# A change to a kernel

A Trainium2 kernel in raw Bass. Each change is traced through the code before it is run; then its result is given, and at the end why.

## The inputs

From the reference program:

~~~python
kernel_name = 'mk_seq_postln_d1_jaxref_r4_88f30e'
~~~

The reference program's inputs, by name, type and shape:

~~~text
L0_attn_x: float32 [16, 512, 256]
L0_attn_qkv_w: float32 [768, 256]
L0_attn_proj_w: float32 [256, 256]
L0_attn_proj_b: float32 [256]
L0_attn_slopes: float32 [16]
L0_ffn_routing_W: float32 [8, 256]
L0_ffn_expert_bias: float32 [8]
L0_ffn_sW1: float32 [256, 128]
L0_ffn_sb1: float32 [128]
L0_ffn_sW2: float32 [128, 256]
L0_ffn_sb2: float32 [256]
L0_ffn_rW1: float32 [8, 256, 128]
L0_ffn_rb1: float32 [8, 128]
L0_ffn_rW2: float32 [8, 128, 256]
L0_ffn_rb2: float32 [8, 256]
~~~

## The kernel

This version passes the check below. Parts that the changes do not touch are left out, as marked.

~~~python
from contextlib import ExitStack
import numpy as np
import concourse.bass as bass
from concourse import mybir
ALU = mybir.AluOpType
ACT = mybir.ActivationFunctionType
F32 = mybir.dt.float32
BF16 = mybir.dt.bfloat16
F16 = mybir.dt.float16
F32R = mybir.dt.float32r
AX = mybir.AxisListType.X
NB, T, C = 16, 512, 256
H, D = 16, 16
E = 8
# ... lines 15 to 44 stand in the diff
def bank_uses():
# ... lines 46 to 52 stand in the diff
def build(nc, A, out):
    with ExitStack() as ctx:
        _build(nc, ctx, A, out)
def _build(nc, ctx, A, out):
    def sb(name, shape, dt=F32):
        return ctx.enter_context(nc.sbuf_tensor(name, shape, dt))
    def ps(name, shape, dt=F32):
        return ctx.enter_context(nc.psum_tensor(name, shape, dt))
    def dr(name, shape, dt):
# ... lines 62 to 69 stand in the diff
    wqkv = sb("wqkv", [128, 2, 768])
    wp = sb("wp", [128, 4, C])
    w1 = [sb(f"w1_{i}", [128, 9, 2, 128]) for i in range(2)]
    w2 = sb("w2", [128, 9, C])
    rw = sb("rw", [128, 2, 32])
    b1 = sb("b1", [128, 9])
    ebb = sb("ebb", [128, 4, E])
    sb2 = sb("sb2", [128, C])
    rb2 = sb("rb2", [E, C])
# ... lines 79 to 96 stand in the diff
    sc = sb("sc", [128, 2, 16])
    scr = sb("scr", [128, 2, 16])
    z = sb("z", [128, 4, C])
    x1 = [sb(f"x1_{i}", [128, 4, C]) for i in range(2)]
    x1T = [sb(f"x1T_{i}", [128, 2, T]) for i in range(2)]
# ... lines 102 to 110 left out
    th = sb("th", [128, T])
    cf = sb("cf", [128, 2, T])
    zb = sb("zb", [128, T])
    hs = [sb(f"hs{i}", [128, T]) for i in range(2)]
    pS = [ps(f"pS{i}", [128, T]) for i in range(2)]
    pT = [ps(f"pT{i}", [128, T]) for i in range(2)]
# ... lines 117 to 142 stand in the diff
    s_th, s_a, s_hs, s_z2, s_o = (sem(n) for n in ("s_th", "s_a", "s_hs", "s_z2", "s_o"))
    G = bank_uses()
    SETS = 5
    def R(i):
        return rr[:, i, :, :]
    def RB(i):
        return rm[:, i, :].rearrange("p (t a) -> p t a", a=1).broadcast_to([128, 4, E])
# ... lines 150 to 168 stand in the diff
            if b:
                e.wait_ge(s_x1, b)
            e.dma_start(z[:, :, :], A["x"][b].rearrange("(t p) c -> p t c", p=128)).then_inc(l_x, 16)
        def parts_out(b, i):
            half_, side = divmod(i, 2)
            hs_ = slice(half_ * 8, half_ * 8 + 8)
# ... lines 175 to 203 stand in the diff
            e.dma_start(d_sum[g % 2][:, :], pvs[16:128:32, g % SETS, :]).then_inc(sum_w[g % 2], 16)
        def sums_in(g):
# ... lines 206 to 212 left out
        def rec_rows(g):
            e.wait_ge(rec_w[g % 2], 16 * (g // 2 + 1))
            if g > 1:
                e.wait_ge(s_att, g - 1)
# ... lines 217 to 219 left out
        def comb_out(b):
            e.wait_ge(g_free, full("comb", 0, b))
            e.dma_start(d_comb, cT[:, :]).then_inc(comb_w, 16)
# ... lines 223 to 229 stand in the diff
        load_xT(0)
        e.dma_start(rope[:, 0, :], A["k_cos"]).then_inc(l_rope, 16)
        e.dma_start(rope[:, 1, :], A["k_sin"]).then_inc(l_rope, 16)
        e.dma_start(idf[:, :], A["k_idf"]).then_inc(l_id, 16)
        load_x(0)
        e.dma_start(wp[:, :, :], A["wp"]).then_inc(l_w, 16)
        for t_, e_ in stage:
            e.dma_start(t_.rearrange("p (e c n) -> p e c n", c=2, n=128), A["w1"][:, e_]).then_inc(l_w, 16)
        e.dma_start(w2[:, :, :], A["w2"]).then_inc(l_w, 16)
        e.dma_start(rw[:, :, :], A["rwT"]).then_inc(l_w, 16)
        e.dma_start(b1[:, :], A["b1"]).then_inc(l_w, 16)
        e.dma_start(sb2[:, :], A["sb2"].rearrange("(a c) -> a c", a=1).broadcast_to([128, C])).then_inc(l_w, 16)
        for t in range(4):
            e.dma_start(ebb[:, t, :], A["eb"].rearrange("(a c) -> a c", a=1).broadcast_to([128, E])).then_inc(l_w, 16)
# ... lines 244 to 252 stand in the diff
            if s > 16 and s % 16 == 3 and s <= NT + 3:
                m_rows_in((s - 3) // 16 - 1)
# ... lines 255 to 261 left out
                if (b := due(s, EVAC + 8 + 16 * g)) >= 0:
                    rec_rows(4 * b + g)
# ... lines 264 to 273 stand in the diff
                    assemble(2 * b + i)
            if (b := due(s, XT_LOAD)) > 0:
                load_xT(b)
            if (b := due(s, NORM1 + 1 - 64)) > 0:
                load_x(b)
            if (b := due(s, NORM2 + 1)) >= 0:
                e.wait_ge(s_o, b + 1)
                e.dma_start(out[b].rearrange("(t p) c -> p t c", p=128), x1[b % 2][:, :, :]).then_inc(out_w, 16)
# ... lines 282 to 310 stand in the diff
            e.wait_ge(s_exp, 4 * w + 4)
            e.wait_ge(g_free, full("v", 1, b))
            if kt == 0 and g > 0:
                e.wait_ge(s_ev, g)
            for hh in range(4):
                h = (g % 4) * 4 + hh
                last = e.matmul(pV[32 * hh:32 * hh + 32, :], vv[b % 2][:, kt, h, :], ee[:, w % 3, hh, :],
                                start=(kt == 0), stop=(kt == 3))
            last.then_inc(s_pv, 1)
# ... lines 320 to 352 stand in the diff
            if b == 0:
                e.wait_ge(l_id, 16)
            for t in range(4):
                last = e.transpose(pG[:, t * 128:t * 128 + 128], x1[b % 2][:, t, c * 128:c * 128 + 128], idf[:, :])
            last.then_inc(g_full, 1)
        def route(b):
            bank("route", 0, b)
            e.wait_ge(g_free, full("turn", 1, b))
            for n in range(4):
                for t in range(4):
                    last = e.matmul(pG[32 * t:32 * t + 32, 0:128], rw[:, n // 2, :],
                                    x1T[n % 2][:, n // 2, t * 128:t * 128 + 128], start=(n == 0), stop=(n == 3))
            last.then_inc(g_full, 1)
        def logits(b):
            bank("logits", 0, b)
            e.transpose(pG[:, 0:128], lgT[:, :], idf[:, :]).then_inc(g_full, 1)
        def comb(b):
            bank("comb", 0, b)
            e.wait_ge(s_comb, b + 1)
# ... lines 372 to 425 stand in the diff
            if (b := due(s, ROUTE)) >= 0:
                route(b)
            if (b := due(s, ROUTE + 1)) >= 0:
                logits(b)
# ... lines 430 to 437 stand in the diff
        def link(ins):
            nonlocal links
            links += 1
            ins.then_inc(s_link, 1)
# ... lines 442 to 456 stand in the diff
            e.transpose(mT[:, i, :], mp[:, i, :, :, :].rearrange("p h a t -> p (h a t)")).then_inc(s_mT, 1)
        def reciprocals(g):
# ... lines 459 to 461 left out
            e.reciprocal(scr[:, g % 2, :], sc[:, g % 2, :]).then_inc(s_rec, 1)
        def scale_att(g):
            e.wait_ge(rec_in[g % 2], 64 * (g // 2 + 1))
            e.tensor_tensor(pvs[:, g % SETS, :], pvs[:, g % SETS, :], rb[:, g % 2, :], ALU.mult).then_inc(s_att, 1)
        def shuffle(b, i):
            e.wait_ge(g_free, full("qk", i, b))
            if 4 * b + i:
                e.wait_ge(s_part, 4 * b + i)
            e.stream_shuffle(sh[:, :], raw[:, :], SWAP).then_inc(s_sh, 1)
        def rotate(i):
            e.wait_ge(s_sh, i + 1)
            if i == 0:
                e.wait_ge(l_rope, 32)
            link(e.tensor_tensor(raw[:, :], raw[:, :], rope[:, 0, :], ALU.mult))
# ... lines 476 to 489 stand in the diff
            e.wait_ge(g_full, full("proj", j, b))
            e.tensor_tensor(zz, pG[:, :], zz, ALU.add).then_inc(g_free, 1)
            e.wait_ge(g_free, full("proj", j, b))
            for t in (2 * j, 2 * j + 1):
                link(e.bn_stats(st[:, 0, t, :], z[:, t, :]))
        def variances(k):
# ... lines 496 to 499 left out
            e.tensor_scalar(ve[:, k, :], mv[:, k, :, 1], EPS, None, ALU.add).then_inc(s_ve, 1)
        def norm1(b):
# ... lines 502 to 506 left out
            for t in range(4):
                last = e.tensor_scalar(x1[b % 2][:, t, :], z[:, t, :], mv[:, 0, t, 0:1], rs[:, 0, t:t + 1],
# ... lines 509 to 544 left out
        def top(b, n):
            src = (7, 11)[n]
# ... lines 547 to 559 left out
            linked()
            if n == 0:
                link(e.scalar_tensor_tensor(R(11), R(8), -1e30, R(7), ALU.mult, ALU.add))
# ... lines 563 to 583 stand in the diff
            e.wait_ge(s_x1b, b + 1)
            e.tensor_tensor(xx, pD[j][:, :, :].rearrange("p t c -> p (t c)"), xx, ALU.add).then_inc(s_z2, 1)
            e.wait_ge(s_z2, 2 * b + j + 1)
            for t in (2 * j, 2 * j + 1):
                link(e.bn_stats(st[:, 1, t, :], x1[b % 2][:, t, :]))
        def norm2(b):
            e.wait_ge(s_pow, pows(b, 1))
            for t in range(4):
# ... lines 592 to 639 stand in the diff
            for c in range(2):
                if (b := due(s, TURN[c] + 1)) >= 0:
# ... lines 642 to 644 left out
            for g in range(4):
                if (b := due(s, EVAC + 5 + 16 * g)) >= 0:
                    reciprocals(4 * b + g)
# ... lines 648 to 654 stand in the diff
            if (b := due(s, NORM1)) >= 0:
                norm1(b)
            for part in range(2):
                if (b := due(s, SOFTPLUS + part)) >= 0:
                    softplus(b, part)
            for n in range(2):
# ... lines 661 to 667 stand in the diff
            if (b := due(s, NORM2)) >= 0:
# ... lines 669 to 684 stand in the diff
            w, hh = u // 4, u % 4
            e.wait_ge(s_t, u + 1)
# ... lines 687 to 694 stand in the diff
                e.wait_ge(g_full, full("proj", 1, (g - SETS) // 4))
            e.copy(pvs[:, g % SETS, :], pV[:, :]).then_inc(s_ev, 1)
        def qk(b, i):
            e.wait_ge(g_full, full("qk", i, b))
            if 4 * b + i:
                e.wait_ge(s_part, 4 * b + i)
            e.copy(raw[:, :], pG[:, :]).then_inc(g_free, 1)
        def v(b, j):
            e.wait_ge(g_full, full("v", j, b))
            if b == 0:
                e.wait_ge(s_set, 1)
            if b > 1:
                e.wait_ge(s_pv, 16 * (b - 1))
            e.copy(vv[b % 2][:, 2 * j:2 * j + 2, :, 0:16],
                   pG[:, :].rearrange("p (k h d) -> p k h d", k=2, h=H)).then_inc(g_free, 1)
# ... lines 710 to 717 left out
        def comb(b):
# ... lines 719 to 721 left out
            e.copy(cT[:, :], pG[0:E, 0:T]).then_inc(g_free, 1)
        def up(b, x):
            n = 9 * b + x
            e.wait_ge(g_full, full("up", x, b))
            if n > 0:
                e.wait_ge(s_hs, n)
            if n == 0:
                e.wait_ge(s_w1, 1)
            e.activation(zb[:, :], pG[:, :], ACT.Identity, bias=b1[:, x:x + 1]).then_inc(g_free, 1)
            e.wait_ge(g_free, full("up", x, b))
# ... lines 732 to 744 stand in the diff
            for g in range(4):
# ... lines 746 to 755 stand in the diff
                    turn_high(b, c)
            if (b := due(s, ROUTE)) >= 0:
                route(b)
            if (b := due(s, ROUTE + 3)) >= 0:
                e.wait_ge(s_lg, b + 1)
                e.activation(R(3), R(2), ACT.Exp).then_inc(s_u, 1)
# ... lines 762 to 768 stand in the diff
        ropes = 0
        def rotate(n):
            nonlocal ropes
            def step(out_, a, b_, op):
                nonlocal ropes
                ropes += 1
                e.tensor_tensor(out_, a, b_, op).then_inc(s_rope, 1)
            e.wait_ge(s_sh, n + 1)
# ... lines 777 to 795 stand in the diff
                if b == 0:
                    e.wait_ge(l_w, 224)
                for t in range(4):
                    last = e.tensor_tensor(x1[b % 2][:, t, :], x1[b % 2][:, t, :], sb2[:, :], ALU.add)
                last.then_inc(s_x1b, 1)
            if (b := due(s, SOFTPLUS + 2)) >= 0:
# ... lines 802 to 811 stand in the diff
    f = np.float32
    t = {}
    inv = (f(1.0) / (f(10000.0) ** (np.arange(0, D, 2, dtype=f) / f(D)))).astype(f)
    fr = (np.arange(T, dtype=f)[:, None] * inv[None, :]).astype(f)
    row = np.arange(128) % D
# ... lines 817 to 833 stand in the diff
def kernel(**inputs):
# ... lines 835 to 839 left out
    wp = np.zeros((4, 4, 32, C), np.float32)
# ... lines 841 to 843 left out
    w1 = np.concatenate([i["L0_ffn_sW1"][None], i["L0_ffn_rW1"]])
# ... lines 845 to 864 left out
~~~

## The check

Each version is built for the chip and then run in the instruction-level simulator with its race detector on. The run must end, and the outputs must be finite and agree with the reference within bounds. A version can fail by a data race, a semaphore race, a deadlock, NaN or inf, wrong values, a read of memory that it has not written, or a refusal by the build. The simulator fills memory that was never written with NaN and refuses most reads of bytes that still belong to an earlier tile.

## Change 1, to the kernel above

~~~diff
--- before.py
+++ after.py
@@ -15,30 +15,29 @@
 NT = NB * 64
 LAG = 29
 PVLAG = 5
-ROWS = 116
 EPS = 1e-5
-QPART = (0, 0, 1, 1, 0, 2)
-KPART = (0, 1, 0, 1, 2, 0)
+NBOUND = 7
 SWAP = [(i // 16) * 16 + (i % 16 + 8) % 16 for i in range(32)]
-QK = (-62, -53, -44, -34)
-V = (-13, -11)
-ASSEMBLE = (-24, -2)
-XT_LOAD = -73
+QK = ((-56, -55), (-40, -39), (-24, -23), (-8, -7))
+V = ((-36, -35), (-20, -19))
+XT_LOAD = -70
+ASSEMBLE = (-29, 6)
 EVAC = 46
-PROJ = (105, 107)
-NORM1 = 110
-TURN = (112, 114)
-ROUTE = 116
-UP = (119, 134, 138, 143, 147, 152, 156, 161, 165)
-SOFTPLUS = 120
-TOP2 = 126
-COMB = 129
-NORM2 = 172
-FIRST, LAST = -73, NT + 112
-BANK = ([(("qk", i), QK[i]) for i in range(4)] + [(("v", j), V[j]) for j in range(2)]
-        + [(("proj", j), PROJ[j]) for j in range(2)] + [(("turn", c), TURN[c]) for c in range(2)]
+PROJ = ((107, 107, 108, 108), (109, 109, 111, 111))
+NORM1 = 113
+TURN = (115, 116)
+ROUTE = 117
+UP = ((120, 120), (137, 137), (141, 141), (145, 145), (149, 149), (153, 153), (157, 157), (161, 161), (165, 165))
+DOWN = 3
+SOFTPLUS = 121
+TOP2 = 128
+COMB = 131
+NORM2 = 174
+FIRST, LAST = -57, NT + 114
+BANK = ([(("qk", i), QK[i][0]) for i in range(4)] + [(("v", j), V[j][0]) for j in range(2)]
+        + [(("proj", j), PROJ[j][0]) for j in range(2)] + [(("turn", c), TURN[c]) for c in range(2)]
         + [(("route", 0), ROUTE), (("logits", 0), ROUTE + 1), (("comb", 0), COMB)]
-        + [(("up", e), UP[e]) for e in range(9)])
+        + [(("up", e), UP[e][0]) for e in range(9)])
 def due(s, at):
     b, r = divmod(s - at, 64)
     return b if r == 0 and 0 <= b < NB else -1
@@ -46,7 +45,7 @@
     order = [(job, due(s, at)) for s in range(FIRST, LAST) for job, at in BANK if due(s, at) >= 0]
     return {use: n for n, use in enumerate(order)}
 def pows(b, k):
-    order = [(b_, k_) for s in range(FIRST, LAST) for k_, at in ((0, PROJ[1] + 1), (1, UP[8] + 5)) if (b_ := due(s, at)) >= 0]
+    order = [(b_, k_) for s in range(FIRST, LAST) for k_, at in ((0, PROJ[1][-1] + 1), (1, NORM2 - 1)) if (b_ := due(s, at)) >= 0]
     return order.index((b, k)) + 1
 def downs(n):
     return 10 * (n // 9) + n % 9 + 1
@@ -62,8 +61,8 @@
         return nc.dram_tensor(name, shape, dt, kind="Internal").ap()
     def sem(name):
         return ctx.enter_context(nc.semaphore(name))
-    qa = [sb(f"qa{i}", [128, 8, T], BF16) for i in range(3)]
-    ka = [sb(f"ka{i}", [128, 8, T], BF16) for i in range(3)]
+    qa = [sb(f"qa{i}", [128, 4, T]) for i in range(3)]
+    ka = [sb(f"ka{i}", [128, 4, T]) for i in range(3)]
     ee = sb("ee", [128, 3, 4, T])
     vv = [sb(f"vv{i}", [128, 4, H, 32]) for i in range(2)]
     xT = sb("xT", [128, 2, T])
@@ -79,18 +78,18 @@
     rope = sb("rope", [128, 2, T])
     raw = sb("raw", [128, T])
     sh = sb("sh", [128, T])
-    parts = sb("parts", [128, 3, T], BF16)
+    parts = sb("parts", [128, 2, T])
     idf = sb("idf", [128, 128])
-    tri = sb("tri", [128, 2, 128], BF16)
-    mA = sb("mA", [128, 2, H, 128], F16)
-    mB = sb("mB", [128, H, 128], F16)
+    tri = sb("tri", [128, 4, 128], BF16)
+    msk = sb("msk", [128, 2, 64], BF16)
+    mAB = sb("mAB", [128, 2, 8, 64], BF16)
     sl = sb("sl", [128, H])
-    slp = sb("slp", [128, 2, H])
-    slq = sb("slq", [128, 2, H], F16)
+    slb = sb("slb", [128, H], BF16)
+    slp = sb("slp", [128, 7, H])
     slc = sb("slc", [128, 1])
     negm = sb("negm", [128, 2, 4, 4])
-    mp = sb("mp", [128, 2, 4, 2, 4], BF16)
-    mT = sb("mT", [128, 2, 32], BF16)
+    mp = sb("mp", [128, 2, 4, 2, 4])
+    mT = sb("mT", [128, 2, 32])
     lgT = sb("lgT", [128, 128])
     pvs = sb("pvs", [128, 5, T])
     rb = sb("rb", [128, 2, T])
@@ -117,26 +116,26 @@
     pV = ps("pV", [128, T])
     pG = ps("pG", [128, T])
     pD = [ps(f"pD{i}", [128, 2, C]) for i in range(2)]
-    d_part = [dr(f"d_part{i}", [2, 3, H, D, T], BF16) for i in range(2)]
-    d_bias = dr("d_bias", [2, 3, 3, H, T], BF16)
-    d_m = dr("d_m", [2, 4, 4, 2, 4, 32], BF16)
+    d_part = [dr(f"d_part{i}", [2, 2, H, D, T], F32) for i in range(2)]
+    d_bias = [dr("d_qbias", [2 * NBOUND, H, T], F32), dr("d_kbias", [2 * NBOUND + 2, H, T], F32)]
+    d_m = dr("d_m", [2, 4, 4, 2, 4, 32], F32)
     d_sum = [dr(f"d_sum{i}", [4, T], F32) for i in range(2)]
     d_comb = dr("d_comb", [E, T], F32)
     d_rec = [dr(f"d_rec{i}", [4, T], F32) for i in range(2)]
-    hot, pos, pv_ = ee[:, 0, 1, 0:H], ee[:, 0, 0, 0:384], ee[:, 1, 0, 0:384]
-    pb = cf[:, :, :].rearrange("p a t -> p (a t)").bitcast(BF16)[:, 0:1536].rearrange("p (a t) -> p a t", a=3)
+    hot = ee[:, 1, 0, 0:H]
+    pos = ee[:, 0, :, :].rearrange("p a t -> p (a t)")[:, 0:30 * 64].rearrange("p (r e) -> p r e", e=64)
     stage = ((x1[0][:, :, :].rearrange("p t c -> p (t c)"), slice(0, 4)),
              (x1[1][:, :, :].rearrange("p t c -> p (t c)"), slice(4, 8)), (th[:, 0:C], slice(8, 9)))
-    l_qkv, l_xT, l_rope, l_sl, l_pos, l_ind, l_id, l_x, l_w = (
-        sem(n) for n in ("l_qkv", "l_xT", "l_rope", "l_sl", "l_pos", "l_ind", "l_id", "l_x", "l_w"))
+    l_qkv, l_xT, l_rope, l_sl, l_pos, l_id, l_x, l_w = (
+        sem(n) for n in ("l_qkv", "l_xT", "l_rope", "l_sl", "l_pos", "l_id", "l_x", "l_w"))
     b_w, comb_w, out_w, p_w = sem("b_w"), sem("comb_w"), sem("out_w"), sem("p_w")
     qk_in = [sem(f"qk_in{i}") for i in range(3)]
     m_w, m_in, sum_w, sum_in, rec_w, rec_in, cf_in = (
         [sem(f"{n}{i}") for i in range(2)] for n in ("m_w", "m_in", "sum_w", "sum_in", "rec_w", "rec_in", "cf_in"))
     s_s, s_max, s_t, s_exp, s_pv, s_ev = (sem(n) for n in ("s_s", "s_max", "s_t", "s_exp", "s_pv", "s_ev"))
     g_full, g_free, s_d = sem("g_full"), sem("g_free"), sem("s_d")
-    s_link, s_set, s_bias, s_mA, s_w1, s_rb2 = (
-        sem(n) for n in ("s_link", "s_set", "s_bias", "s_mA", "s_w1", "s_rb2"))
+    s_link, s_set, s_bias, s_slope, s_qscale, s_w1, s_w2 = (
+        sem(n) for n in ("s_link", "s_set", "s_bias", "s_slope", "s_qscale", "s_w1", "s_w2"))
     s_mT, s_sh, s_rec, s_att, s_rope, s_part = (sem(n) for n in ("s_mT", "s_sh", "s_rec", "s_att", "s_rope", "s_part"))
     s_ve, s_pow, s_x1, s_x1T, s_x1b = (sem(n) for n in ("s_ve", "s_pow", "s_x1", "s_x1T", "s_x1b"))
     s_lg, s_u, s_sp, s_act, s_comb = (sem(n) for n in ("s_lg", "s_u", "s_sp", "s_act", "s_comb"))
@@ -150,19 +149,20 @@
     def full(job, i, b):
         return G[(job, i), b] + 1
     def units_in(unit):
-        return 16 * 14 * (unit // 3 + 1)
+        return 16 * 16 * (unit // 3 + 1)
     block = ctx.enter_context(nc.Block())
     @block.sync
     def _(e):
         def bias_rows(u):
             hs_ = slice((u % 2) * 8, (u % 2) * 8 + 8)
-            e.dma_start(ka[u % 3][96:105, :, :],
-                        d_bias[0].rearrange("r p h t -> (r p) h t")[:, hs_, :]).then_inc(qk_in[u % 3], 16)
-            e.dma_start(qa[u % 3][105:114, :, :],
-                        d_bias[1].rearrange("r p h t -> (r p) h t")[:, hs_, :]).then_inc(qk_in[u % 3], 16)
+            for dst, src in ((qa[u % 3], d_bias[0]), (ka[u % 3], d_bias[1])):
+                for half_ in range(2):
+                    r0 = 64 * half_ + 48
+                    e.dma_start(dst[r0:r0 + (14 if src is d_bias[0] else 16), :, :],
+                                src[:, hs_].rearrange("r (a c) t -> c r a t", c=2)[half_]).then_inc(qk_in[u % 3], 16)
         def load_xT(b):
             if b:
-                e.wait_ge(g_full, full("v", 1, b - 1))
+                e.wait_ge(g_full, full("qk", 3, b - 1))
             e.dma_start(xT[:, :, :], A["xT"].rearrange("(c p) n -> p c n", p=128)[:, :, b * T:(b + 1) * T]
                         ).then_inc(l_xT, 16)
         def load_x(b):
@@ -175,29 +175,33 @@
             e.wait_ge(s_part, 4 * b + i + 1)
             if b > 1:
                 e.wait_ge(qk_in[(2 * (b - 2) + half_) % 3], units_in(2 * (b - 2) + half_))
-            for p in range(3):
-                e.dma_start(d_part[b % 2][side, p, hs_].rearrange("h d t -> (h d) t"), parts[:, p, :]).then_inc(p_w, 16)
+            e.dma_start(d_part[b % 2][side].rearrange("p h d t -> h d p t")[hs_].rearrange("h d p t -> (h d) p t"),
+                        parts[:, :, :]).then_inc(p_w, 16)
         def assemble(u):
             if u > 2:
                 e.wait_ge(s_t, 32 * (u - 2))
             if u == 0:
-                e.wait_ge(b_w, 48)
+                e.wait_ge(b_w, 32)
             bias_rows(u)
             hs_ = slice((u % 2) * 8, (u % 2) * 8 + 8)
-            e.wait_ge(p_w, 48 * (2 * u + 2))
+            e.wait_ge(p_w, 16 * (2 * u + 2))
             for side in range(2):
                 dst = (qa, ka)[side][u % 3]
-                for n, p in enumerate((QPART, KPART)[side]):
-                    e.dma_start(dst[16 * n:16 * n + 16, :, :],
-                                d_part[u // 2 % 2][side, p, hs_].rearrange("h d t -> d h t")).then_inc(qk_in[u % 3], 16)
+                for n, p in enumerate(((0, 0, 1), (0, 1, 0))[side]):
+                    for half_ in range(2):
+                        r0 = 64 * half_ + 16 * n
+                        e.dma_start(dst[r0:r0 + 16, :, :],
+                                    d_part[u // 2 % 2][side, p, hs_].rearrange("(a c) d t -> c d a t", c=2)[half_]
+                                    ).then_inc(qk_in[u % 3], 16)
         def m_out(g):
             e.wait_ge(s_mT, g + 1)
             e.dma_start(d_m[g % 2].rearrange("a h p t i -> (a h p t) i"), mT[:, g % 2, :]).then_inc(m_w[g % 2], 16)
         def m_rows_in(g):
-            i, u, h0 = g % 2, g // 2, (g % 2) * 4
+            i, u = g % 2, g // 2
             e.wait_ge(m_w[i], 16 * (g // 2 + 1))
             for j in range(4):
-                e.dma_start(qa[u % 3][114:116, h0 + j, :].rearrange("p (t a i) -> p t a i", t=4, a=4),
+                r0 = 64 * (j % 2) + 62
+                e.dma_start(qa[u % 3][r0:r0 + 2, 2 * i + j // 2, :].rearrange("p (t a i) -> p t a i", t=4, a=4),
                             d_m[i][:, j].rearrange("a p t i -> p t a i")).then_inc(m_in[i], 16)
         def sums_out(g):
             e.wait_ge(s_ev, g + 1)
@@ -223,7 +227,7 @@
         def cf_load(b, x):
             n = 8 * b + x - 1
             if n > 1:
-                e.wait_ge(s_a, 9 * ((n - 2) // 8) + (n - 2) % 8 + 2)
+                e.wait_ge(s_a, n - 1)
             e.wait_ge(comb_w, 16 * (b + 1))
             e.dma_start(cf[:, x % 2, :], d_comb[x - 1:x].broadcast_to([128, T])).then_inc(cf_in[x % 2], 16)
         e.dma_start(wqkv[:, :, :], A["qkv_wT"].rearrange("(c p) n -> p c n", p=128)).then_inc(l_qkv, 16)
@@ -244,9 +248,8 @@
         e.dma_start(rb2[:, :], A["rb2"]).then_inc(l_w, 16)
         e.dma_start(wkey[:, :, :], A["k_key"]).then_inc(l_w, 16)
         e.wait_ge(s_bias, 1)
-        for p in range(3):
-            e.dma_start(d_bias[:, :, p].rearrange("s r h (c e) -> (h c) (s r) e", c=8),
-                        pb[:, p, 0:384].rearrange("p (k e) -> p k e", k=6)).then_inc(b_w, 16)
+        e.dma_start(d_bias[0].rearrange("r h (c e) -> (h c) r e", c=8), pos[:, 0:14, :]).then_inc(b_w, 16)
+        e.dma_start(d_bias[1].rearrange("r h (c e) -> (h c) r e", c=8), pos[:, 14:30, :]).then_inc(b_w, 16)
         for s in range(FIRST, LAST):
             if s > 16 and s % 16 == 1 and s <= NT + 1:
                 m_out((s - 1) // 16 - 1)
@@ -264,10 +267,10 @@
             if (b := due(s, COMB + 1)) >= 0:
                 comb_out(b)
             for x in range(1, 9):
-                if (b := due(s, COMB + 3 if x < 3 else UP[x - 2] + 2)) >= 0:
+                if (b := due(s, COMB + 3 if x < 3 else UP[x - 2][-1] + 2)) >= 0:
                     cf_load(b, x)
             for i in range(4):
-                if (b := due(s, QK[i] + 6)) >= 0:
+                if (b := due(s, QK[i][-1] + 6)) >= 0:
                     parts_out(b, i)
             for i in range(2):
                 if (b := due(s, ASSEMBLE[i])) >= 0:
@@ -282,29 +285,38 @@
         e.wait_ge(out_w, 16 * NB)
     @block.tensor
     def _(e):
-        def scores(s):
-            u, h, t = s // 32, (s // 4) % 16, s % 4
-            qs = slice(t * 128, t * 128 + 128)
+        def score_wait(s):
+            u = s // 32
             e.wait_ge(qk_in[u % 3], units_in(u))
-            if s == 0:
-                e.wait_ge(l_ind, 96)
-                e.wait_ge(s_set, 1)
             if s > 1:
                 e.wait_ge(s_max, s - 1)
-            e.matmul(pS[s % 2][:, :], qa[u % 3][0:114, h % 8, qs], ka[u % 3][0:114, h % 8, :], start=True, stop=False)
-            e.matmul(pS[s % 2][:, qs], tri[:, 1, :], mB[:, h, :], start=False, stop=True).then_inc(s_s, 1)
-        def turned_scores(u):
-            g, kt, hh = u // 16, (u % 16) // 4, u % 4
-            un, h = u // 32, (g % 4) * 4 + hh
-            ks = slice(kt * 128, kt * 128 + 128)
+        def score_rows(s):
+            u, i, t, hh = s // 32, (s // 8) % 4, (s % 8) // 2, s % 2
+            r = slice(64 * hh, 64 * hh + 62)
+            e.matmul(pS[s % 2][:, :], qa[u % 3][r, i, t * 128:t * 128 + 128].bitcast(F32R),
+                     ka[u % 3][r, i, :].bitcast(F32R), start=True, stop=False)
+        def score_block(s, a):
+            i, t, hh = (s // 8) % 8, (s % 8) // 2, s % 2
+            r, c0 = slice(64 * hh, 64 * hh + 64), t * 128 + 64 * a
+            last = e.matmul(pS[s % 2][:, c0:c0 + 64], tri[r, a, :], mAB[r, 1, i, :], start=False, stop=(a == 1))
+            if a == 1:
+                last.then_inc(s_s, 1)
+        def turned_wait(u):
+            g = u // 16
             e.wait_ge(m_in[g % 2], 64 * (g // 2 + 1))
-            if u == 0:
-                e.wait_ge(s_mA, 1)
             if u > 1:
                 e.wait_ge(s_exp, u - 1)
-            e.matmul(pT[u % 2][:, :], ka[un % 3][0:ROWS, h % 8, ks], qa[un % 3][0:ROWS, h % 8, :], start=True, stop=False)
-            e.matmul(pT[u % 2][:, ks], tri[:, 0, :], mA[:, 0, h, :], start=False, stop=False)
-            e.matmul(pT[u % 2][:, ks], tri[:, 0, :], mA[:, 1, h, :], start=False, stop=True).then_inc(s_t, 1)
+        def turned_rows(u):
+            un, kt, i, hh = u // 32, (u % 16) // 4, (u // 16 % 2) * 2 + (u % 4) // 2, u % 2
+            r = slice(64 * hh, 64 * hh + 64)
+            e.matmul(pT[u % 2][:, :], ka[un % 3][r, i, kt * 128:kt * 128 + 128].bitcast(F32R),
+                     qa[un % 3][r, i, :].bitcast(F32R), start=True, stop=False)
+        def turned_block(u, a):
+            kt, i, hh = (u % 16) // 4, (u // 16 % 4) * 2 + (u % 4) // 2, u % 2
+            r, c0 = slice(64 * hh, 64 * hh + 64), kt * 128 + 64 * a
+            last = e.matmul(pT[u % 2][:, c0:c0 + 64], tri[r, 2 + a, :], mAB[r, 0, i, :], start=False, stop=(a == 1))
+            if a == 1:
+                last.then_inc(s_t, 1)
         def weighted_values(w):
             g, kt = w // 4, w % 4
             b = g // 4
@@ -320,33 +332,38 @@
         def bank(job, i, b):
             if G[(job, i), b]:
                 e.wait_ge(g_free, G[(job, i), b])
-        def qk(b, i):
+        def qk(b, i, c):
             half_, side = divmod(i, 2)
             col = side * 256 + half_ * 128
-            bank("qk", i, b)
-            e.wait_ge(l_xT, 16 * (b + 1))
-            if b == 0:
-                e.wait_ge(l_qkv, 16)
-            e.matmul(pG[:, :], wqkv[:, 0, col:col + 128], xT[:, 0, :], start=True, stop=False)
-            e.matmul(pG[:, :], wqkv[:, 1, col:col + 128], xT[:, 1, :], start=False, stop=True).then_inc(g_full, 1)
-        def v(b, j):
-            bank("v", j, b)
-            for t in range(2):
-                for c in range(2):
-                    last = e.matmul(pG[:, t * C:(t + 1) * C], xT[:, c, (2 * j + t) * 128:(2 * j + t + 1) * 128],
-                                    wqkv[:, c, 512:768], start=(c == 0), stop=(c == 1))
-            last.then_inc(g_full, 1)
-        def proj(b, j):
-            bank("proj", j, b)
-            e.wait_ge(s_att, 4 * b + 4)
-            if b == 0:
-                e.wait_ge(l_w, 224)
-            for t in range(2):
-                for g in range(4):
-                    last = e.matmul(pG[:, t * C:(t + 1) * C],
-                                    pvs[:, (4 * b + g) % SETS, (2 * j + t) * 128:(2 * j + t + 1) * 128],
-                                    wp[:, g, :], start=(g == 0), stop=(g == 3))
-            last.then_inc(g_full, 1)
+            if c == 0:
+                bank("qk", i, b)
+                e.wait_ge(l_xT, 16 * (b + 1))
+                if b == 0:
+                    e.wait_ge(s_qscale, 1)
+            last = e.matmul(pG[:, :], wqkv[:, c, col:col + 128], xT[:, c, :], start=(c == 0), stop=(c == 1))
+            if c == 1:
+                last.then_inc(g_full, 1)
+        def v(b, j, t):
+            if t == 0:
+                bank("v", j, b)
+            for c in range(2):
+                last = e.matmul(pG[:, t * C:(t + 1) * C], xT[:, c, (2 * j + t) * 128:(2 * j + t + 1) * 128],
+                                wqkv[:, c, 512:768], start=(c == 0), stop=(c == 1))
+            if t == 1:
+                last.then_inc(g_full, 1)
+        def proj(b, j, n):
+            if n == 0:
+                bank("proj", j, b)
+                e.wait_ge(s_att, 4 * b + 4)
+                if b == 0:
+                    e.wait_ge(l_w, 224)
+            t = n // 2
+            for g in (2 * (n % 2), 2 * (n % 2) + 1):
+                last = e.matmul(pG[:, t * C:(t + 1) * C],
+                                pvs[:, (4 * b + g) % SETS, (2 * j + t) * 128:(2 * j + t + 1) * 128],
+                                wp[:, g, :], start=(g == 0), stop=(g == 3))
+            if n == 3:
+                last.then_inc(g_full, 1)
         def turn(b, c):
             bank("turn", c, b)
             e.wait_ge(s_x1, b + 1)
@@ -372,54 +389,73 @@
             for t in range(4):
                 last = e.transpose(pG[0:E, t * 128:t * 128 + 128], R(10)[:, t, :], idf[:, :])
             last.then_inc(g_full, 1)
-        def up(b, x):
-            bank("up", x, b)
-            e.wait_ge(g_free, full("turn", 1, b))
-            if b == 0:
-                e.wait_ge(s_w1, 1)
-            for c in range(2):
-                for k, (i, j) in enumerate(((0, 0), (0, 1), (1, 0))):
-                    last = e.matmul(pG[:, :], w1[i][:, x, c, :].bitcast(F32R), x1T[j][:, c, :].bitcast(F32R),
-                                    start=(c == 0 and k == 0), stop=(c == 1 and k == 2))
-            last.then_inc(g_full, 1)
-        def down(b, x):
+        def up(b, x, c):
+            if c == 0:
+                bank("up", x, b)
+                e.wait_ge(g_free, full("turn", 1, b))
+                if b == 0:
+                    e.wait_ge(s_w1, 1)
+            for k, (i, j) in enumerate(((0, 0), (0, 1), (1, 0))):
+                last = e.matmul(pG[:, :], w1[i][:, x, c, :].bitcast(F32R), x1T[j][:, c, :].bitcast(F32R),
+                                start=(c == 0 and k == 0), stop=(c == 1 and k == 2))
+            if c == 1:
+                last.then_inc(g_full, 1)
+        def down(b, x, half_):
             n = 9 * b + x
-            e.wait_ge(s_hs, n + 1)
-            if x == 0 and b > 0:
-                e.wait_ge(s_z2, 2 * b)
-            for t in range(4):
+            if half_ == 0:
+                e.wait_ge(s_hs, n + 1)
+                if n == 0:
+                    e.wait_ge(s_w2, 1)
+                if x == 0 and b > 0:
+                    e.wait_ge(s_z2, 2 * b)
+            for t in (2 * half_, 2 * half_ + 1):
                 last = e.matmul(pD[t // 2][:, t % 2, :], hs[n % 2][:, t * 128:t * 128 + 128], w2[:, x, :],
                                 start=(x == 0 and t % 2 == 0), stop=False, skip_group_check=True)
-            last.then_inc(s_d, 1)
+            if half_ == 1:
+                last.then_inc(s_d, 1)
         def down_bias(b):
-            if b == 0:
-                e.wait_ge(s_rb2, 1)
             for t in range(4):
                 last = e.matmul(pD[t // 2][:, t % 2, :], cT[:, t * 128:t * 128 + 128], rb2[:, :],
                                 start=False, stop=True, skip_group_check=True)
             last.then_inc(s_d, 1)
+        def step(s):
+            u = s - LAG
+            if 0 <= s < NT:
+                if s == 0:
+                    e.wait_ge(s_slope, 4)
+                score_wait(s)
+                score_rows(s)
+            if 0 <= u < NT:
+                turned_wait(u)
+                turned_rows(u)
+            for a in range(2):
+                if 0 <= s < NT:
+                    score_block(s, a)
+                if 0 <= u < NT:
+                    turned_block(u, a)
         for s in range(FIRST, LAST):
-            if 0 <= s < NT:
-                scores(s)
-            if 0 <= s - LAG < NT:
-                turned_scores(s - LAG)
+            step(s)
             w, r = divmod(s - LAG - PVLAG, 4)
             if r == 0 and 0 <= w < NT // 4:
                 weighted_values(w)
             for x in range(9):
-                if (b := due(s, UP[x] + 3)) >= 0:
-                    down(b, x)
-                    if x == 8:
-                        down_bias(b)
+                for half_ in range(2):
+                    if (b := due(s, UP[x][-1] + DOWN + half_)) >= 0:
+                        down(b, x, half_)
+                if x == 8 and (b := due(s, UP[x][-1] + DOWN + 2)) >= 0:
+                    down_bias(b)
             for i in range(4):
-                if (b := due(s, QK[i])) >= 0:
-                    qk(b, i)
+                for c in range(2):
+                    if (b := due(s, QK[i][c])) >= 0:
+                        qk(b, i, c)
             for j in range(2):
-                if (b := due(s, V[j])) >= 0:
-                    v(b, j)
+                for t in range(2):
+                    if (b := due(s, V[j][t])) >= 0:
+                        v(b, j, t)
             for j in range(2):
-                if (b := due(s, PROJ[j])) >= 0:
-                    proj(b, j)
+                for n in range(4):
+                    if (b := due(s, PROJ[j][n])) >= 0:
+                        proj(b, j, n)
             for c in range(2):
                 if (b := due(s, TURN[c])) >= 0:
                     turn(b, c)
@@ -430,8 +466,9 @@
             if (b := due(s, COMB)) >= 0:
                 comb(b)
             for x in range(9):
-                if (b := due(s, UP[x])) >= 0:
-                    up(b, x)
+                for c in range(2):
+                    if (b := due(s, UP[x][c])) >= 0:
+                        up(b, x, c)
     @block.vector
     def _(e):
         links = 0
@@ -442,15 +479,15 @@
         def linked():
             e.wait_ge(s_link, links)
         def row_max(s):
-            g, j, t = s // 16, (s // 4) % 4, s % 4
+            g, j, t = s // 16, (s % 16) // 8 * 2 + s % 2, (s % 8) // 2
             e.wait_ge(s_s, s + 1)
             e.tensor_reduce(negm[:, g % 2, j, t:t + 1], pS[s % 2][:, :], AX, ALU.max, negate=True).then_inc(s_max, 1)
         def m_split(g):
             i = g % 2
             e.wait_ge(s_max, 16 * g + 16)
-            link(e.tensor_copy(mp[:, i, :, 0, :], negm[:, i, :, :]))
-            linked()
-            link(e.tensor_tensor(mp[:, i, :, 1, :], negm[:, i, :, :], mp[:, i, :, 0, :], ALU.subtract))
+            link(e.tensor_copy(mp[:, i, :, 0, :].bitcast(F32R), negm[:, i, :, :]))
+            linked()
+            link(e.tensor_tensor(mp[:, i, :, 1, :].bitcast(F32R), negm[:, i, :, :], mp[:, i, :, 0, :], ALU.subtract))
             linked()
             if g > 1:
                 e.wait_ge(m_w[i], 16 * (g // 2))
@@ -476,14 +513,12 @@
             link(e.tensor_tensor(sh[:, :], sh[:, :], rope[:, 1, :], ALU.mult))
             linked()
             if i:
-                e.wait_ge(p_w, 48 * i)
-            link(e.tensor_tensor(parts[:, 0, :], raw[:, :], sh[:, :], ALU.add))
+                e.wait_ge(p_w, 16 * i)
             link(e.tensor_tensor(raw[:, :], raw[:, :], sh[:, :], ALU.add))
             linked()
-            link(e.tensor_tensor(parts[:, 1, :], raw[:, :], parts[:, 0, :], ALU.subtract))
-            link(e.tensor_tensor(raw[:, :], raw[:, :], parts[:, 0, :], ALU.subtract))
-            linked()
-            e.tensor_tensor(parts[:, 2, :], raw[:, :], parts[:, 1, :], ALU.subtract).then_inc(s_part, 1)
+            link(e.tensor_copy(parts[:, 0, :].bitcast(F32R), raw[:, :]))
+            linked()
+            e.tensor_tensor(parts[:, 1, :].bitcast(F32R), raw[:, :], parts[:, 0, :], ALU.subtract).then_inc(s_part, 1)
         def residual(b, j):
             zz = z[:, 2 * j:2 * j + 2, :].rearrange("p t c -> p (t c)")
             e.wait_ge(l_x, 16 * (b + 1))
@@ -563,21 +598,18 @@
             else:
                 link(e.tensor_tensor(R(10), R(8), R(9), ALU.add))
                 linked()
-                e.scalar_tensor_tensor(R(10), R(10), 0.5, R(7), ALU.mult, ALU.mult).then_inc(s_comb, 1)
+                e.tensor_tensor(R(10), R(10), R(7), ALU.mult).then_inc(s_comb, 1)
         def gate(b, x):
             n = 9 * b + x
             h_ = hs[n % 2]
-            e.wait_ge(g_free, full("up", x, b))
-            if n > 1:
-                e.wait_ge(s_d, downs(n - 2))
+            e.wait_ge(s_th, n + 1)
             if x == 0:
-                e.tensor_scalar(h_[:, :], zb[:, :], 0.5, None, ALU.mult).then_inc(s_a, 1)
+                if n > 1:
+                    e.wait_ge(s_d, downs(n - 2))
+                e.scalar_tensor_tensor(h_[:, :], th[:, :], 1.0, zb[:, :], ALU.add, ALU.mult).then_inc(s_hs, 1)
             else:
-                e.wait_ge(cf_in[x % 2], 16 * (4 * b + (x + 1) // 2))
-                e.tensor_tensor(h_[:, :], zb[:, :], cf[:, x % 2, :], ALU.mult).then_inc(s_a, 1)
-            e.wait_ge(s_a, n + 1)
-            e.wait_ge(s_th, n + 1)
-            e.scalar_tensor_tensor(h_[:, :], th[:, :], 1.0, h_[:, :], ALU.add, ALU.mult).then_inc(s_hs, 1)
+                e.wait_ge(s_a, 8 * b + x)
+                e.scalar_tensor_tensor(h_[:, :], th[:, :], 1.0, h_[:, :], ALU.add, ALU.mult).then_inc(s_hs, 1)
         def residual2(b, j):
             xx = x1[b % 2][:, 2 * j:2 * j + 2, :].rearrange("p t c -> p (t c)")
             e.wait_ge(s_d, 10 * (b + 1))
@@ -592,48 +624,58 @@
                 last = e.tensor_scalar(x1[b % 2][:, t, :], x1[b % 2][:, t, :], mv[:, 1, t, 0:1], rs[:, 1, t:t + 1],
                                        ALU.subtract, ALU.mult)
             last.then_inc(s_o, 1)
-        def spread(dst, m, p):
-            v_ = tri[:, m, :].rearrange("p (a j) -> p a j", a=1).broadcast_to([128, H, 128])
-            c_ = slq[:, p, :].rearrange("p (h a) -> p h a", a=1).broadcast_to([128, H, 128])
-            return e.tensor_tensor(dst, v_, c_, ALU.mult)
         for i in range(2):
             e.memset(vv[i][:, :, :, 16:32], 1.0)
         e.memset(half[:, 0, :], -0.5)
         e.memset(half[:, 1, :], 0.5).then_inc(s_set, 1)
-        e.wait_ge(l_sl, 32)
-        link(e.tensor_scalar(slp[:, 0, :], sl[:, :], -32.0, None, ALU.mult))
+        def P(n):
+            return slp[:, n, :]
+        e.wait_ge(l_sl, 48)
+        link(e.tensor_scalar(P(0), sl[:, :], 32.0, None, ALU.mult))
         linked()
-        link(e.tensor_scalar(slq[:, 0, :], slp[:, 0, :], 65504.0, -65504.0, ALU.min, ALU.max))
+        link(e.tensor_copy(slb[:, :], P(0)))
+        link(e.tensor_tensor(P(1), P(0), P(0), ALU.mult))
         linked()
-        link(e.tensor_tensor(slp[:, 1, :], slp[:, 0, :], slq[:, 0, :], ALU.subtract))
+        link(e.tensor_scalar(P(1), P(1), 1e-37, None, ALU.is_le))
+        link(e.tensor_copy(P(2), slb[:, :]))
         linked()
-        link(e.tensor_scalar(slq[:, 1, :], slp[:, 1, :], 65504.0, -65504.0, ALU.min, ALU.max))
+        link(e.tensor_tensor(P(3), P(0), P(1), ALU.add))
         linked()
-        spread(mB[:, :, :], 0, 0).then_inc(s_set, 1)
+        link(e.tensor_tensor(P(4), P(2), P(1), ALU.add))
+        link(e.reciprocal(P(5), P(3)))
+        linked()
+        link(e.tensor_tensor(P(5), P(4), P(5), ALU.mult))
+        link(e.reciprocal(P(6), P(4)))
+        linked()
+        link(e.scalar_tensor_tensor(P(6), P(3), 0.25, P(6), ALU.mult, ALU.mult))
+        e.wait_ge(l_qkv, 16)
+        for c in range(2):
+            q_ = wqkv[:, c, 0:256].rearrange("p (h d) -> p h d", h=H)
+            last = e.tensor_tensor(q_, q_, P(5).rearrange("p (h a) -> p h a", a=1).broadcast_to([128, H, D]), ALU.mult)
+        last.then_inc(s_qscale, 1)
         e.wait_ge(l_pos, 32)
-        link(e.tensor_tensor(hot, sl[:, :], hot, ALU.mult))
+        link(e.tensor_tensor(hot, P(2), hot, ALU.mult))
         linked()
         link(e.tensor_reduce(slc[:, :], hot, AX, ALU.add))
         linked()
-        link(e.tensor_scalar(pv_, pos, slc[:, 0:1], 32.0, ALU.mult, ALU.mult))
-        linked()
-        link(e.tensor_copy(pb[:, 0, 0:384], pv_))
-        linked()
-        link(e.tensor_tensor(pv_, pv_, pb[:, 0, 0:384], ALU.subtract))
-        linked()
-        link(e.tensor_copy(pb[:, 1, 0:384], pv_))
-        linked()
-        e.tensor_tensor(pb[:, 2, 0:384], pv_, pb[:, 1, 0:384], ALU.subtract).then_inc(s_bias, 1)
+        e.tensor_scalar(pos[:, 0:7, :], pos[:, 0:7, :], slc[:, 0:1], None, ALU.mult)
+        e.tensor_scalar(pos[:, 21:28, :], pos[:, 21:28, :], slc[:, 0:1], None, ALU.mult).then_inc(s_bias, 1)
+        for half_ in range(2):
+            r = slice(64 * half_, 64 * half_ + 64)
+            c_ = slp[r, 2, :].rearrange("p (i c a) -> p c i a", c=2, a=1)[:, half_].broadcast_to([64, 8, 64])
+            for k in range(2):
+                m_ = msk[r, k, :].rearrange("p (a j) -> p a j", a=1).broadcast_to([64, 8, 64])
+                e.tensor_tensor(mAB[r, k, :, :], m_, c_, ALU.mult).then_inc(s_slope, 1)
         for s in range(FIRST, LAST):
             if 0 <= s < NT:
                 row_max(s)
             if s > 0 and s % 16 == 0 and s <= NT:
                 m_split(s // 16 - 1)
             for x in range(9):
-                if (b := due(s, UP[x] + 1)) >= 0:
+                if (b := due(s, UP[x][-1] + 2)) >= 0:
                     gate(b, x)
             for j in range(2):
-                if (b := due(s, PROJ[j] + 1)) >= 0:
+                if (b := due(s, PROJ[j][-1] + 1)) >= 0:
                     residual(b, j)
                     if j == 1:
                         variances(0)
@@ -648,7 +690,7 @@
                 if (b := due(s, EVAC + 10 + 16 * g)) >= 0:
                     scale_att(4 * b + g)
             for i in range(4):
-                if (b := due(s, QK[i] + 1)) >= 0:
+                if (b := due(s, QK[i][-1] + 1)) >= 0:
                     shuffle(b, i)
                     if b == 0:
                         rotate(i)
@@ -661,7 +703,7 @@
                 if (b := due(s, TOP2 + n)) >= 0:
                     top(b, n)
             for j in range(2):
-                if (b := due(s, UP[8] + 4 + j)) >= 0:
+                if (b := due(s, NORM2 - 2 + j)) >= 0:
                     residual2(b, j)
                     if j == 1:
                         variances(1)
@@ -669,16 +711,13 @@
                 norm2(b)
             if s == -20:
                 e.wait_ge(l_w, 224)
-                for p in range(2):
-                    last = spread(mA[:, p, :, :], 1, p)
-                last.then_inc(s_mA, 1)
                 for t_, e_ in stage:
                     w_ = [w[:, e_, :, :].rearrange("p e c n -> p (e c n)") for w in w1]
                     link(e.tensor_copy(w_[0].bitcast(F32R), t_))
                     linked()
                     last = e.tensor_tensor(w_[1].bitcast(F32R), t_, w_[0], ALU.subtract)
                 last.then_inc(s_w1, 1)
-                e.tensor_scalar(rb2[:, :], rb2[:, :], 2.0, None, ALU.mult).then_inc(s_rb2, 1)
+                e.tensor_scalar(w2[:, :, :], w2[:, :, :], 0.5, None, ALU.mult).then_inc(s_w2, 1)
     @block.scalar
     def _(e):
         def exps(u):
@@ -687,8 +726,9 @@
             if w > 2:
                 e.wait_ge(s_pv, w - 2)
             if u == 0:
-                e.wait_ge(s_bias, 1)
-            e.activation(ee[:, w % 3, hh, :], pT[u % 2][:, :], ACT.Exp, scale=0.25).then_inc(s_exp, 1)
+                e.wait_ge(b_w, 32)
+            h = (u // 16 % 4) * 4 + hh
+            e.activation(ee[:, w % 3, hh, :], pT[u % 2][:, :], ACT.Exp, scale=slp[:, 6, h:h + 1]).then_inc(s_exp, 1)
         def evacuate(g):
             e.wait_ge(s_pv, 4 * g + 4)
             if g >= SETS:
@@ -732,13 +772,9 @@
             e.activation(th[:, :], zb[:, :], ACT.Tanh, scale=0.5).then_inc(s_th, 1)
         e.dma_start(sl[:, :], A["slopes"].rearrange("(a h) -> a h", a=1).broadcast_to([128, H])).then_inc(l_sl, 16)
         e.dma_start(tri[:, :, :], A["k_tri"]).then_inc(l_sl, 16)
+        e.dma_start(msk[:, :, :], A["k_msk"]).then_inc(l_sl, 16)
         e.dma_start(hot, A["k_hot"]).then_inc(l_pos, 16)
         e.dma_start(pos, A["k_pos"]).then_inc(l_pos, 16)
-        for i in range(3):
-            e.dma_start(qa[i][96:105, :, :], A["k_qind"].rearrange("r (a t) -> r a t", a=1).broadcast_to([9, 8, T])
-                        ).then_inc(l_ind, 16)
-            e.dma_start(ka[i][105:116, :, :], A["k_kind"].rearrange("r (a t) -> r a t", a=1).broadcast_to([11, 8, T])
-                        ).then_inc(l_ind, 16)
         for s in range(FIRST, LAST):
             if 0 <= s - LAG < NT:
                 exps(s - LAG)
@@ -746,10 +782,10 @@
                 if (b := due(s, EVAC + 16 * g)) >= 0:
                     evacuate(4 * b + g)
             for i in range(4):
-                if (b := due(s, QK[i])) >= 0:
+                if (b := due(s, QK[i][-1])) >= 0:
                     qk(b, i)
             for j in range(2):
-                if (b := due(s, V[j])) >= 0:
+                if (b := due(s, V[j][-1])) >= 0:
                     v(b, j)
             for c in range(2):
                 if (b := due(s, TURN[c])) >= 0:
@@ -762,7 +798,7 @@
             if (b := due(s, COMB)) >= 0:
                 comb(b)
             for x in range(9):
-                if (b := due(s, UP[x])) >= 0:
+                if (b := due(s, UP[x][-1])) >= 0:
                     up(b, x)
     @block.gpsimd
     def _(e):
@@ -777,19 +813,28 @@
             step(raw[:, :], raw[:, :], rope[:, 0, :], ALU.mult)
             step(sh[:, :], sh[:, :], rope[:, 1, :], ALU.mult)
             e.wait_ge(s_rope, ropes)
-            e.wait_ge(p_w, 48 * n)
-            step(parts[:, 0, :], raw[:, :], sh[:, :], ALU.add)
+            e.wait_ge(p_w, 16 * n)
             step(raw[:, :], raw[:, :], sh[:, :], ALU.add)
             e.wait_ge(s_rope, ropes)
-            step(parts[:, 1, :], raw[:, :], parts[:, 0, :], ALU.subtract)
-            step(raw[:, :], raw[:, :], parts[:, 0, :], ALU.subtract)
+            ropes += 1
+            e.tensor_copy(parts[:, 0, :].bitcast(F32R), raw[:, :]).then_inc(s_rope, 1)
             e.wait_ge(s_rope, ropes)
-            e.tensor_tensor(parts[:, 2, :], raw[:, :], parts[:, 1, :], ALU.subtract).then_inc(s_part, 1)
+            e.tensor_tensor(parts[:, 1, :].bitcast(F32R), raw[:, :], parts[:, 0, :], ALU.subtract).then_inc(s_part, 1)
+        def weigh(b, x):
+            n = 9 * b + x
+            e.wait_ge(g_free, full("up", x, b))
+            if n > 1:
+                e.wait_ge(s_d, downs(n - 2))
+            e.wait_ge(cf_in[x % 2], 16 * (4 * b + (x + 1) // 2))
+            e.tensor_tensor(hs[n % 2][:, :], zb[:, :], cf[:, x % 2, :], ALU.mult).then_inc(s_a, 1)
         def rstd(b, k):
             e.wait_ge(s_ve, pows(b, k))
             e.tensor_tensor(rs[:, k, :], ve[:, k, :], half[:, 0, 0:4], ALU.pow).then_inc(s_pow, 1)
         for s in range(FIRST, LAST):
-            if (b := due(s, PROJ[1] + 1)) >= 0:
+            for x in range(1, 9):
+                if (b := due(s, UP[x][-1] + 1)) >= 0:
+                    weigh(b, x)
+            if (b := due(s, PROJ[1][-1] + 1)) >= 0:
                 rstd(b, 0)
             if (b := due(s, TURN[1] + 1)) >= 0:
                 e.wait_ge(g_full, full("turn", 1, b))
@@ -802,10 +847,10 @@
                 e.wait_ge(s_sp, b + 1)
                 e.tensor_tensor(R(7).rearrange("p t e -> p (t e)"), R(6).rearrange("p t e -> p (t e)"), half[:, 1, :],
                                 ALU.pow).then_inc(s_act, 1)
-            if (b := due(s, UP[8] + 5)) >= 0:
+            if (b := due(s, NORM2 - 1)) >= 0:
                 rstd(b, 1)
             for i in range(4):
-                if (b := due(s, QK[i] + 1)) > 0:
+                if (b := due(s, QK[i][-1] + 1)) > 0:
                     rotate(4 * b + i)
 def tables():
     bf = mybir.dt.np(BF16)
@@ -817,17 +862,21 @@
     t["k_cos"] = np.ascontiguousarray(np.cos(fr).astype(f)[:, row % 8].T)
     sign = np.where(row < 8, f(-1), f(1))[:, None]
     t["k_sin"] = np.ascontiguousarray(np.sin(fr).astype(f)[:, row % 8].T * sign)
-    j = np.arange(128)
     t["k_hot"] = (np.arange(128)[:, None] // 8 == np.arange(H)[None, :]).astype(f)
-    t["k_tri"] = np.stack([(j[None, :] <= j[:, None]), (j[:, None] < j[None, :])], 1).astype(bf)
-    x = np.arange(T)
-    kv = np.stack([(x - 128 * (r + 1)) * (x // 128 == r) for r in range(3)])
-    qv = np.stack([-(x - 128 * (r + 1)) * (x // 128 > r) for r in range(3)])
-    pos = np.stack([kv, qv]).reshape(6, 8, 64).transpose(1, 0, 2).reshape(8, 384)
-    t["k_pos"] = np.tile(pos, (16, 1)).astype(f)
-    t["k_qind"] = np.repeat(np.stack([x // 128 > r for r in range(3)]), 3, 0).astype(bf)
-    t["k_kind"] = np.concatenate([np.repeat(np.stack([x // 128 == r for r in range(3)]), 3, 0),
-                                  np.ones((2, T), bool)]).astype(bf)
+    k = np.arange(64)
+    below = k[:, None] < k[None, :]
+    tri = np.zeros((64, 4, 128), bool)
+    for a in range(2):
+        tri[:, a, 64 * a:64 * a + 64] = below
+        tri[:, 2 + a, 64 * a:64 * a + 64] = k[None, :] <= k[:, None]
+    t["k_tri"] = np.tile(tri, (2, 1, 1)).astype(bf)
+    t["k_msk"] = -np.tile(np.stack([below, k[None, :] <= k[:, None]], 1), (2, 1, 1)).astype(f)
+    t["k_msk"] = t["k_msk"].astype(bf)
+    c, r, e = np.arange(8)[:, None, None], np.arange(NBOUND)[None, :, None], np.arange(64)[None, None, :]
+    above = np.broadcast_to(c > r, (8, NBOUND, 64))
+    here = np.broadcast_to(c == r, (8, NBOUND, 64))
+    pos = np.concatenate([above, -(64 * (c - r - 1) + e) * above, (e - 64) * here, here, np.ones((8, 2, 64))], 1)
+    t["k_pos"] = np.tile(pos, (16, 1, 1)).astype(f)
     t["k_idf"] = np.eye(128, dtype=f)
     t["k_key"] = np.broadcast_to((8 - np.arange(E)).astype(f), (128, 4, E)).copy()
     return t
~~~

### Trace

1. The diff, hunk by hunk.
- Schedule: `QK`, `V`, `PROJ` and `UP` become tuples of steps per job. `FIRST` becomes -57. `BANK` takes the first step of each job, and `pows` follows.
- Buffers: `qa`/`ka` become fp32 [128,4,T], `parts` has two terms, `mA`/`mB` give way to `mAB` and `msk`, and `slb` and `slp` are new.
- DRAM scratch: `d_part`, `d_bias` and `d_m` become fp32. `pos` takes over `ee[:,0]`, and `hot` moves to `ee[:,1,0]`.
- SP: 16 DMAs per unit, `p_w` counted per 16, `b_w` 32, and `load_xT` waits on `("qk",3)`.
- PE: scores split into rows and blocks; `qk`, `v`, `proj`, `up` and `down` are cut into pieces; new `step`.
- DVE: `m_split`, rotate, `gate`, scale set-up, `s_qscale`, `s_slope`, `s_w2`.
- ACT: exps with a scale AP, new evacuation steps. Pool: `weigh`, rotate. Tables rebuilt.

2. Unit counts. `bias_rows` issues 2 x 2 = 4 DMAs, and `assemble` 2 x 3 x 2 = 12. The sum of 16 meets `16 * 16 * (unit // 3 + 1)`. `p_w` rises by 16 per `parts_out`, so `16 * (2 * u + 2)` for u = 0 needs 32. Parts 0 and 1 go out at -55+6 = -49 and -39+6 = -33, and `assemble(0)` comes at -29. For u = 1, parts 2 and 3 go out at -17 and -1, and the assembly comes at 6. SP does not block itself here.

3. Does `assemble` overwrite operands still in use? u = 3 falls at s = 70 and waits `s_t` 32, which turned unit 31 meets at s = 60. u = 4 falls at 99 and waits 64, met by turned unit 63 at s = 92. Both waits are satisfiable.

4. Rows of `qa`/`ka`. Each 64-row half holds 48 rows from parts, then 14 bias rows for q (48..61) and 2 from `m_rows_in` at `64 * (j % 2) + 62`. The k half takes 16 bias rows, with ones last. `score_rows` reads 62 rows and `turned_rows` 64, the latter after `m_in`. No row is read unwritten.

5. Set-up. `l_sl` reaches 48 by three DMAs, and `l_pos` 32 by two. `pos` needs 30 x 64 = 1920 of the 2048 elements in `ee[:,0]`. `hot` lies in `ee[:,1]`, so they are disjoint. The exps for u = 0 wait `b_w` 32, which follows `s_bias`, so `ee` is free by then and `P(6)` has completed through the later `linked()`. `s_slope` gets four increments, and PE waits for 4. `l_w` is wp 1, stage 3, w2, rw, b1, sb2, ebb 4, rb2, wkey = 14 DMAs = 224, which matches.

6. `weigh` and `gate`. `s_a` now rises once for each x in 1..8. `gate` waits `8 * b + x`, which is exactly this expert's count. `cf_load` with n = 8b+x-1 waits n-1, the use of slot n-2. For n = 2 that is count 1, the first `weigh`. ACT rewrites `zb` only after `s_hs` n. This chain holds.

7. The shared bank `pG`. A job now spans several steps, while `bank` is called only on its first piece: `e.wait_ge(g_free, G[(job, i), b])`. The order in `G` comes from first steps. Do two jobs overlap in time? Modulo 64:
- QK: 8-9, 24-25, 40-41, 56-57.
- V: 28-29, 44-45.
- PROJ[0]: 107, 107, 108, 108, so 43-44.
- PROJ[1]: 109, 109, 111, 111, so 45-47.
- TURN: 51, 52. ROUTE and logits: 53, 54. COMB: 3.
- UP: 56, 9, 13, 17, 21, 25, 29, 33, 37.

UP[1] at 137 shares a step with the second piece of QK[0] (136, 137). PE runs `qk` before `up`, so that overlap closes. UP[5] at 153 with QK[1] (152, 153) and UP[6] at 157 with V[0] (156, 157) close in the same way. PROJ[0] against V[1] does not look closed.

8. PE by hand at s = 107. `due(107,107)` is 0, so `proj(0,0,0)` and `proj(0,0,1)` are issued. Uses before it in `G`: qk0 at -56, 8, 72; qk1 at -40, 24, 88; qk2 at -24, 40, 104; qk3 at -8, 56; v0 at -36, 28, 92; v1 at -20, 44. That makes 3+3+3+2+3+2 = 16. So G[("proj",0),0] = 16, and the wait for `g_free` 16 is met. The `s_att` 4 wait is met by `scale_att` at 46+48+10 = 104. Pieces 0 and 1 carry no increment; only `if n == 3: last.then_inc(g_full, 1)` does.

9. PE at s = 108. 108 - (-20) = 128, so `due(s, V[1][0])` gives b = 2. The `v` loop stands before the `proj` loop, so `v(2, 1, 0)` comes first: `if t == 0: bank("v", j, b)`. Its index in `G` is 17, directly after the proj at 107, so PE waits for `g_free` >= 17.

10. Who gives the 17th increment? It belongs to the proj evacuation in `residual(0,0)` on DVE: `e.wait_ge(g_full, full("proj", j, b))`, which is `g_full` >= 17, then `.then_inc(g_free, 1)`. The 17th `g_full` comes from `proj(0,0,3)` at s = 108, which stands behind the blocked wait in PE's own stream. Could another evacuation supply it? Each ACT copy waits its own `g_full`. The first 16 uses have given their 16, and the next, v(2,1), needs `g_full` 18. None remains, so the cycle is PE on DVE on PE. The reorder window of PE moves only weight loads ahead, as the Trainium skill's page on TensorE has it; matmuls stay in program order, and the sequencer wait blocks the later instructions.

11. A second case of the same kind: at s = 120, 120+8 = 128, so `qk(2,3,0)` is issued, then `up(0,0,0)` at UP[0] = (120, 120). `up` is ordered after qk3, whose c = 1 piece is only at 121. This too would block, but later.

12. Is anything earlier fatal? `load_xT(b)` waits on qk3 of b-1 at -8/-7 and runs at -6, after both V jobs, so `xT` is free. XT_LOAD = -70 lies below FIRST, but b = 0 is loaded separately. `parts` and `mp`, whose values reach the fp32r operands `qa` and `ka`, are written through `bitcast(F32R)`. The parts of `ACT.Exp` with `scale=slp[:, 6, h:h + 1]` are legal as a [128,1] pointer operand. SBUF does not grow: `qa` stays 8192 bytes per partition, and `mA`/`mB` shrink to `mAB`.

13. Weighing. The printed lines give a wait at PE step 108 whose increment depends on a matmul behind it in the same queue. It is independent of timing and certain on every schedule. The step 120 case comes after it. The forecast is a deadlock.

Verdict before the run: it deadlocks (chance of passing: 4 in 100).

### Result

The version deadlocked.

~~~text
DeadlockException: Deadlock detected!
simulate(): machine quiescent with 31 timeline(s) still parked — deadlock:
  Core 0: ACT waits for PE, PE waits for ACT.
  Core 0: ACT is stuck at I-23417 (EventSemaphore, just before kernel.py:731): s_t (Sem131) is 80 and must be >= 81. PE I-3773 (Matmult, kernel.py:317) would add 1, but comes 13 instructions after I-3758, where PE is stuck; 943 more instructions would add to it.
  Core 0: PE is stuck at I-3758 (Matmult, kernel.py:350): g_free (Sem136) is 16 and must be >= 17. ACT I-23421 (TensorCopy, kernel.py:748) would add 1, but comes 3 instructions afte
~~~

## Trying a fix

Steps 9 and 10 found it: PE's `g_free` 16, needing 17, is `v(2, 1, 0)` at step 108, ahead of `proj(0, 0, 3)`. ACT's `s_t` 80 follows. Step 11 gives UP[0] against QK[3]. V[0] is mended too: at 157 its evacuation needs `s_pv` 32 from step 158.

~~~diff
--- before.py
+++ after.py
@@ -20,5 +20,5 @@
 SWAP = [(i // 16) * 16 + (i % 16 + 8) % 16 for i in range(32)]
 QK = ((-56, -55), (-40, -39), (-24, -23), (-8, -7))
-V = ((-36, -35), (-20, -19))
+V = ((-34, -33), (-16, -15))
 XT_LOAD = -70
 ASSEMBLE = (-29, 6)
@@ -28,5 +28,5 @@
 TURN = (115, 116)
 ROUTE = 117
-UP = ((120, 120), (137, 137), (141, 141), (145, 145), (149, 149), (153, 153), (157, 157), (161, 161), (165, 165))
+UP = ((121, 121), (137, 137), (141, 141), (145, 145), (149, 149), (153, 153), (157, 157), (161, 161), (165, 165))
 DOWN = 3
 SOFTPLUS = 121
~~~

Modulo 64 the V jobs now hold 30-31 and 48-49, clear of UP[6] at 29 and PROJ at 43-47. UP[0] at 57 follows the last piece of QK[3] in PE order. `v(3, 0)` is copied after the weighted values at 158, and V still precedes QK[3], so `load_xT` stays ordered. `BANK` derives its counts from the same tuples. The left-out evacuation lines, races and numerical bounds remain the risk. Chance of passing: 82 in 100.

The patched version passed the check.

The run confirms that the two changed schedule lines together end the deadlock and pass; the patched version was not run on a chip. It tests neither V[0] nor UP[0] alone, so the need for each rests on the code. The patch cures the fault: pieces and waits stay, and the counts for `pG` follow the new order in `G`, so that `v(2, 1, 0)` at step 112 waits for `g_free` 18. It gives up only dates: V[0] moves two steps later, V[1] four and UP[0] one. The printed lines show no further place to mend.

## Why change 1 failed

The rule comes from the code: a wait at the head of a queue must not need a matmul that stands behind it in the same queue. Before the change each job issued all its matmuls for `pG` in one step, so the order `G` by first steps was also the order of completion.

V[0] adds a second rule, by the code and not shown by a run: an evacuation must not wait for work that PE issues after the next user of the bank. Before the change V[0] stood at -13, long after the weighted values at -34 that its copy waits for.

A chip would hang as well: matmuls keep program order per the Trainium skill's TensorE page, where only weight loads are pulled ahead (not run).

The trace in hindsight. The forecast of a deadlock was right. Steps 7 to 10 decided it: 16 earlier uses, PROJ[0] split over 107 and 108, and `v(2, 1, 0)` waiting ahead of pieces 2 and 3. The message prints ACT and PE where step 10 has DVE and PE; ACT's wait is a consequence, and the DVE part is not shown. The ACT copy that it names for `g_free`, at line 748, is the copy in `v`, which by step 10 itself needs `g_full` 18.

Step 11's second cycle holds in the code and was not reached. The patched version lacks it: `up(0, 0, 0)` comes at 121, behind `qk(2, 3, 1)`, the last piece of that job.

Step 1 is wrong to call `slp` new: it stood there before as [128,2,H] and grows to [128,7,H], which does not touch the verdict.

Step 7 goes wrong on UP[6] with V[0]. The issue order is as it says, but the overlap does not close for b = 3: `up(0, 6, 0)` at 157 waits for the copy of `v(3, 0)`, whose own wait for `s_pv` needs PE's step 158.

To carry over. When jobs sharing one PSUM bank are cut into pieces over several steps and only the first piece waits, fold all piece intervals by the period and check, with the issue order within a step, that no job's first piece is issued between another job's first and last pieces. Then check that each evacuation's other waits are met by work issued before the bank's next user.
